# A change to a kernel

A Trainium2 kernel in raw Bass. Each change is traced through the code before it is run; then its result is given, and at the end why.

## The inputs

From the reference program:

~~~python
kernel_name = 'mk_flamingo_gated_d2_seqx_r8_1e4a97'
~~~

The reference program's inputs, by name, type and shape:

~~~text
x: float32 [16, 256, 128]
ctx_1024: float32 [16, 64, 128]
mask_BxS2_if1: int32 [16, 64]
mask_BxS2_ik0: int32 [16, 64]
g_xattn: float32 [2]
g_ffn: float32 [2]
L0_xattn_Wq: float32 [128, 128]
L0_xattn_Wk: float32 [128, 128]
L0_xattn_Wv: float32 [128, 128]
L0_xattn_Wo: float32 [128, 128]
L0_ffn_wqkv: float32 [2, 128, 1536]
L0_ffn_q_scale: float32 [2, 64]
L0_ffn_k_scale: float32 [2, 64]
L0_ffn_wo: float32 [2, 512, 128]
L0_ffn_ln_g: float32 [2, 128]
L0_ffn_ln_b: float32 [2, 128]
L0_ffn_w1: float32 [2, 128, 682]
L0_ffn_b1: float32 [2, 682]
L0_ffn_w2: float32 [2, 341, 128]
L0_ffn_b2: float32 [2, 128]
L1_xattn_Wq: float32 [128, 128]
L1_xattn_bq: float32 [128]
L1_xattn_Wk: float32 [128, 128]
L1_xattn_bk: float32 [128]
L1_xattn_Wv: float32 [128, 128]
L1_xattn_bv: float32 [128]
L1_xattn_Wfc: float32 [128, 128]
L1_xattn_bfc: float32 [128]
L1_ffn_router_w: float32 [8, 128]
L1_ffn_w1: float32 [128, 1536]
L1_ffn_w2: float32 [1536, 128]
~~~

## The kernel

This version passes the check below. Parts that the changes do not touch are left out, as marked.

~~~python
from contextlib import ExitStack
import numpy as np
import concourse.bass as bass
from concourse import mybir
F32 = mybir.dt.float32
F32R = mybir.dt.float32r
BF16 = mybir.dt.bfloat16
I32 = mybir.dt.int32
U32 = mybir.dt.uint32
ALU = mybir.AluOpType
ACT = mybir.ActivationFunctionType
AX_X = mybir.AxisListType.X
P = 128
D = 128
B, S, SC = 16, 256, 64
T = B * S // P
# ... lines 17 to 23 stand in the diff
QK_SCALE = 8
HID = 341
HCH = [128, 128, 85]
# ... lines 27 to 29 left out
UNROLL = 4
AWAY = -2.0e38
PADDED = -1.0e38
def position_tables():
    f = np.float32
    half = np.arange(0, LD, 2, dtype=f)
# ... lines 36 to 43 left out
    cos, sin = np.cos(fr).astype(f), np.sin(fr).astype(f)
    sgn = np.concatenate([-np.ones(LD // 2, f), np.ones(LD // 2, f)])
    c = np.stack([cos * sc * f(QK_SCALE), cos / sc], 1)
    s = np.stack([sin * sc * sgn * f(QK_SCALE), sin / sc * sgn], 1)
    lay = lambda a: a.reshape(UPS, P, 2, LD).transpose(1, 0, 2, 3).reshape(P, -1).astype(f)
    return lay(c), lay(s)
def constants():
    f = np.float32
    p = np.arange(P)
    cos, sin = position_tables()
# ... lines 54 to 60 stand in the diff
    for u in range(UPS):
        for x in range(2):
            w = 2 * u + x
            for slot, kw in enumerate(local_keys(w)):
                off = (kw - w) * WIN if kw is not None else None
                rel = None if off is None else k[None, :] + off - q[:, None]
                bad = np.ones((P, WIN), bool) if rel is None else (rel > 0) | (rel < -WIN)
                m[:, u, x, slot] = np.where(bad, AWAY, 0)
    causal = np.where(k[None, :] > p[:, None], AWAY, 0).astype(f)
    c16 = np.concatenate([np.eye(P, dtype=f), causal, causal, m.reshape(P, -1)], 1)
# ... lines 71 to 73 left out
def after(eng, sem, count):
    if count > 0:
        eng.wait_ge(sem, count)
def settle(eng, totals):
    for sem, count in totals:
        eng.wait_ge(sem, count)
class Shared:
    def __init__(self, nc, a, out, ctx):
        self.nc, self.a, self.out, self.ctx = nc, a, out, ctx
# ... lines 83 to 89 stand in the diff
        self.own = c32[:, P:P + 4]
        self.halves = c32[:, P + 4:P + 6]
        self.iota = c32[:, P + 6:P + 6 + E]
        o, nt = P + 6 + E, UPS * 2 * LD
        self.cos_t, self.sin_t = c32[:, o:o + nt], c32[:, o + nt:o + 2 * nt]
        self.ident16 = c16[:, 0:P]
        self.causal = c16[0:WIN, P:2 * P]
        self.lmask = c16[:, 2 * P:].rearrange("p (u n) -> p u n", u=UPS)
        self.small = sb("small", 64)
        small = self.small
        self.neg_half, self.one = small[:, 0:1], small[:, 1:2]
        self.tg, self.graw = small[:, 2:6], small[:, 6:10]
        self.bq, self.bk = small[:, 10:11], small[:, 11:12]
        self.wq = [sb(f"wq{l}", D) for l in range(2)]
# ... lines 104 to 119 stand in the diff
        return self.ctx.enter_context(self.nc.semaphore(name))
def tok(t, n):
    return t[:, D * n:D * n + D]
def col(v):
    return v.rearrange("(p o) -> p o", o=1)
class Phase:
# ... lines 126 to 129 left out
    def sb(self, label, cols, dt=F32, rows=P):
        return self.mem.enter_context(self.g.nc.sbuf_tensor(f"{self.name}{self.l}_{label}", [rows, cols], dt))
    def many(self, label, n, cols, dt=F32):
        return [self.sb(f"{label}{i}", cols, dt) for i in range(n)]
    def bank(self, label, n=1):
        return self.mem.enter_context(self.g.nc.psum_tensor(f"{self.name}{self.l}_{label}", [P, 512 * n], F32))
# ... lines 136 to 148 left out
def load_mlp_weights(sp, g, l):
    a, bias = g.a, g.a["L0_ffn_b1"][l]
# ... lines 151 to 164 left out
class Norm:
    def __init__(self, g, name):
        self.g = g
        self.s_st, self.s_rs, self.s_nm = (g.sem(f"{name}_{i}") for i in ("stats", "rstd", "norm"))
    def stats(self, v, k, t, src):
        after(v, self.s_nm, k - 1)
        v.bn_stats(t[:, 0:6], src).then_inc(self.s_st, 1)
        v.wait_ge(self.s_st, 2 * k + 1)
        v.bn_aggr(t[:, 6:8], t[:, 0:6]).then_inc(self.s_st, 1)
    def rstd(self, g, k, t):
        g.wait_ge(self.s_st, 2 * k + 2)
        after(g, self.s_nm, k - 1)
        g.tensor_scalar(t[:, 8:9], t[:, 7:8], 1e-5, None, ALU.add).then_inc(self.s_rs, 1)
        g.wait_ge(self.s_rs, 2 * k + 1)
        g.tensor_tensor(t[:, 9:10], t[:, 8:9], self.g.neg_half, ALU.pow).then_inc(self.s_rs, 1)
    def norm(self, v, k, t, dst, src):
        v.wait_ge(self.s_rs, 2 * k + 2)
        v.tensor_scalar(dst, src, t[:, 6:7], t[:, 9:10], ALU.subtract, ALU.mult).then_inc(self.s_nm, 1)
    def totals(self, k):
        return [(self.s_st, 2 * k), (self.s_rs, 2 * k), (self.s_nm, k)]
# ... lines 185 to 204 stand in the diff
    def sync(self, sp):
        g, a = self.g, self.g.a
        for h in range(2):
            sp.dma_start(self.seqs(self.ctx2T)[:, :, h, :], a["ctxT"].rearrange("p (b k) -> p b k", k=SC)).then_inc(self.s_w, 16)
        sp.dma_start(self.maski[0][:, :], a["mask_BxS2_if1"].rearrange("b s -> (b s)").partition_broadcast(P))\
            .then_inc(self.s_mask, 16)
        sp.dma_start(g.bv[:, :], a["L1_xattn_bv"].partition_broadcast(P)).then_inc(self.s_mask, 16)
        sp.wait_ge(self.s_mask, self.n_mask)
# ... lines 213 to 218 stand in the diff
            act.dma_start(self.wv[:, D * l:D * l + D], a[f"L{l}_xattn_WvT"]).then_inc(self.s_w, 16)
        for l in range(2):
            act.dma_start(g.wk[l][:, :], a[f"L{l}_xattn_WkT"]).then_inc(self.s_w, 16)
        act.dma_start(self.maski[1][:, :], a["mask_BxS2_ik0"].rearrange("b s -> (b s)").partition_broadcast(P))\
            .then_inc(self.s_mask, 16)
# ... lines 224 to 239 stand in the diff
        g = self.g
        pe.wait_ge(self.s_w, self.n_w)
        for n in range(B):
            after(pe, self.s_ve, 2 * (n - 3))
            pe.matmul(self.ps_v[n % 4][:, 0:2 * D], self.ctx2T[:, P * n:P * n + P], self.wv[:, :], start=True, stop=True)\
                .then_inc(self.s_vp, 1)
            if n == 3:
                for l in range(2):
                    for i in range(2):
                        m = pe.matmul(self.ps_k[l][:, 512 * i:512 * i + 512].rearrange("p (b k) -> p b k", k=SC), g.wk[l][:, :],
                                      self.seqs(self.ctx2T)[:, B // 2 * i:B // 2 * i + B // 2, 0, :], start=True, stop=True)
                    m.then_inc(self.s_k, 1)
    def vector(self, v):
        g = self.g
        v.wait_ge(self.s_mask, self.n_mask)
        for n in range(B):
            v.wait_ge(self.s_vp, n + 1)
            v.tensor_copy(tok(g.vall[0], n), self.ps_v[n % 4][:, 0:D]).then_inc(self.s_ve, 1)
            v.tensor_tensor(tok(g.vall[1], n), self.ps_v[n % 4][:, D:2 * D], g.bv[:, :], ALU.add).then_inc(self.s_ve, 1)
# ... lines 259 to 304 stand in the diff
        self.ps_x, self.ps_o, self.ps_d, self.ps_w = (self.bank(f"ps{i}") for i in range(4))
# ... lines 306 to 368 stand in the diff
                              start=False, stop=True)
        m.then_inc(self.s_s, 1)
# ... lines 371 to 388 stand in the diff
            m = pe.matmul(self.ps_o[32 * j:32 * j + 32, S * half:S * half + S], self.vblk[b % 2][:, at:at + 32],
                          self.eT[2 * (b % 2) + half][:, S * j:S * j + S], start=True, stop=True)
# ... lines 391 to 400 stand in the diff
            after(pe, self.s_on, 2 * k)
            for t in range(2):
# ... lines 403 to 409 stand in the diff
            pe.wait_ge(self.s_e, 2 * k + 2)
            after(pe, self.s_oc, k)
# ... lines 412 to 445 stand in the diff
            after(pe, self.s_up, k)
# ... lines 447 to 461 stand in the diff
            for t in range(2):
                m = pe.matmul(self.ps_w[:, D * t:D * t + D], self.onT[b % 2][:, P * t:P * t + P], g.wo[l][:, :], start=True, stop=True)
            m.then_inc(self.s_w, 1)
    def scalar_begin(self, act, l):
        pass
    def exponentials(self, act, l, b, half):
        k = B * l + b
        act.wait_ge(self.s_t, 2 * k + half + 1)
        after(act, self.s_o, k - 1)
# ... lines 471 to 516 stand in the diff
            act.wait_ge(self.s_up, b + 1)
            for t in range(2):
                act.activation(tok(g.y, 2 * b + t), tok(g.x, 2 * b + t), ACT.Identity, bias=st[:, 20 + t:21 + t],
                               scale=st[:, 18 + t:19 + t]).then_inc(self.s_yn, 1)
    def statistics(self, v, signal, k, st, src):
        for t in range(2):
            v.bn_stats(st[:, 6 * t:6 * t + 6], src[:, D * t:D * t + D]).then_inc(signal, 1)
        v.wait_ge(signal, 4 * k + 2)
# ... lines 525 to 533 stand in the diff
        if t == 0:
            after(v, self.s_m, k - 1)
        v.tensor_reduce(self.mx[b % 2][:, XH * t:XH * t + XH], self.ps_s[:, :].rearrange("p (h k) -> p h k", k=SC), AX_X, ALU.max,
# ... lines 537 to 543 stand in the diff
            if l:
# ... lines 545 to 554 stand in the diff
            after(v, self.s_nt, k - 1)
            pairs = self.ps_d[:, :].rearrange("p (r c) -> p r c", c=32)
            inv = self.inv[b % 2][:, :].rearrange("p (r e) -> p r e", e=2)
            v.reciprocal(inv, pairs[:, :, 16:18]).then_inc(self.s_on, 1)
            v.wait_ge(self.s_on, 2 * k + 1)
            v.tensor_tensor(self.on[b % 2][:, :].rearrange("p (r e d) -> p r e d", e=2, d=XD),
                            pairs[:, :, 0:16].rearrange("p r (e d) -> p r e d", e=2),
                            inv.unsqueeze(3).broadcast_to([P, XH, 2, XD]), ALU.mult).then_inc(self.s_on, 1)
        b = s
        if 0 <= b < B:
# ... lines 565 to 574 stand in the diff
            self.statistics(v, self.s_yst, b, self.yst[b % 2], g.x[:, S * b:S * b + S])
        b = s
        if 0 <= b < B:
            k, st = B * l + b, self.st[b % 2]
            v.wait_ge(self.s_rs, 2 * k + 2)
            after(v, self.s_x, k - 1)
            for t in range(2):
                v.tensor_scalar(self.h[b % 2][:, P * t:P * t + P], tok(g.x, 2 * b + t), st[:, 12 + 2 * t:13 + 2 * t],
                                st[:, 18 + t:19 + t], ALU.subtract, ALU.mult).then_inc(self.s_nm, 1)
        b = s - 1
# ... lines 585 to 592 stand in the diff
            else:
# ... lines 594 to 613 stand in the diff
        p.tensor_tensor(st[:, 18:20], st[:, 16:18], self.g.neg_half.broadcast_to([P, 2]), ALU.pow).then_inc(signal, 1)
    def gpsimd(self, p, l, s):
        g = self.g
        b = s
        if 0 <= b < B:
# ... lines 619 to 633 stand in the diff
            p.wait_ge(self.s_yst, 4 * b + 4)
            after(p, self.s_yn, 2 * (b - 1))
            self.root(p, self.s_yrs, b, 4, st)
# ... lines 637 to 657 stand in the diff
            p.wait_ge(self.s_kb, min(k + 4, B * l + B))
            if not l:
                after(p, self.s_yrs, 4 * (b - 4))
            for e in range(2):
                src = g.vall[l][SC * e:SC * e + SC, D * b:D * b + D].rearrange("p (r e d) -> p r e d", e=2, d=XD)[:, :, e, :]
                dst = self.vblk[b % 2][SC * e:SC * e + SC, :].rearrange("p (r c) -> p r c", c=32)
                after(p, self.s_vb, 2 * k + e)
                p.tensor_copy(dst[:, :, XD * e:XD * e + XD], src).then_inc(self.s_vb, 1)
def load_shifted(sp, h, s_d, src, n, k):
    r = n % UNROLL
    sp.dma_start(h[r][:, 0:64], src[:, D * n:D * n + 64]).then_inc(s_d[r], 16)
    sp.dma_start(h[r][1:P, 64:D], src[0:P - 1, D * n + 64:D * n + D]).then_inc(s_d[r], 16)
    if n % 2:
        sp.dma_start(h[r][0:1, 64:D], src[P - 1:P, D * n - 64:D * n]).then_inc(s_d[r], 16)
def landed(k):
    return (48 if k % 2 else 32) * (k // UNROLL + 1)
class Local(Phase):
    def __init__(self, g, first=None):
        super().__init__(g, "a")
        self.signals = first.signals if first else [g.sem(f"a_{i}") for i in (
# ... lines 678 to 682 left out
        self.s_d = first.s_d if first else [g.sem(f"a_d{i}") for i in range(UNROLL)]
        self.s_vx = first.s_vx if first else [g.sem(f"a_vx{i}") for i in range(2)]
# ... lines 685 to 689 left out
        self.hT, self.hTr = self.many("hT", UNROLL, D, F32R), self.many("hTr", UNROLL, D, F32R)
# ... lines 691 to 695 left out
        self.kTr = self.many("kTr", 2, LP * S)
        self.vt, self.vx = self.many("vt", UNROLL, INNER), self.many("vx", 2, INNER)
        self.e, self.eT = self.many("e", 2, LP * 2 * P), self.many("eT", 2, LP * 2 * P)
        self.oT = self.many("oT", 2, INNER)
        self.ps_qk, self.ps_s, self.ps_t = self.bank("ps_qk", 2), self.bank("ps_s", 2), self.bank("ps_t", 2)
        self.ps_a, self.ps_b = self.bank("ps_a"), self.bank("ps_b")
        self.close()
    def totals(self, l):
        k = T * (l + 1)
        done = [(self.s_tab, 4 * (l + 1)), (self.s_z, 4 * (l + 1)), (self.s_wh, l + 1), (self.s_wr, l + 1), (self.s_qk, 2 * k),
# ... lines 706 to 717 left out
    def project_h(self, pe, dst, n, lo):
        h, hr = self.hT[n % UNROLL], self.hTr[n % UNROLL]
# ... lines 720 to 722 left out
    def tensor(self, pe, l):
        g, ps_s, ps_t, ps_a, ps_b = self.g, self.ps_s, self.ps_t, self.ps_a, self.ps_b
        pe.wait_ge(self.s_wh, l + 1)
        pe.wait_ge(self.s_wr, l + 1)
        for s in range(T + 8):
            n = s - 5
            if 0 <= n < T:
# ... lines 730 to 733 left out
                for i in range(2):
                    pe.matmul(ps_s[:, 512 * i:512 * i + 512], g.ident16, g.lmask[:, u, :].unsqueeze(1).broadcast_to([P, 2, 2 * P]),
                              start=True, stop=False)
                    for c in range(4):
                        pair, x = 2 * i + c // 2, c % 2
                        at = P * (2 * pair + x)
                        ky = self.kTr[b % 2][:, S * pair:S * pair + S].rearrange("p (w k) -> p w k", k=WIN)
                        own, other = local_keys(2 * u + x)
# ... lines 742 to 768 left out
            if 0 <= n < T:
# ... lines 770 to 776 left out
                for pair in range(LP):
                    for x in range(2):
                        vv = self.vx[b % 2] if 2 * u + x == 2 else self.vt[n % UNROLL]
                        at = P * (2 * pair + x)
# ... lines 781 to 819 left out
    def scalar(self, act, l):
# ... lines 821 to 823 left out
        for s in range(T + 6):
# ... lines 825 to 837 left out
            if 0 <= n < T:
# ... lines 839 to 841 left out
                for i in range(2 * LP):
                    act.activation(self.e[n % 2][:, P * i:P * i + P], self.ps_s[:, P * i:P * i + P], ACT.Exp,
                                   bias=stat[:, i:i + 1], accum_out=stat[:, 8 + i:9 + i]).then_inc(self.s_e, 1)
# ... lines 845 to 878 left out
    def vector(self, v, l):
        g, ps_s, ps_t, ps_qk = self.g, self.ps_s, self.ps_t, self.ps_qk
# ... lines 881 to 891 left out
        for s in range(T + 8):
# ... lines 893 to 924 left out
            if 0 <= n < T:
# ... lines 926 to 928 left out
                for e in range(2):
                    dst = self.qbd[n % 2][LD * e:LD * e + LD, :].rearrange("p (r e q) -> p r e q", e=2, q=WIN)[:, :, e, :]
# ... lines 931 to 937 left out
            if 0 <= n < T:
# ... lines 939 to 942 left out
                for i in range(2):
                    v.wait_ge(self.s_sq, 2 * k + i + 1)
                    at = slice(INNER * i, INNER * i + INNER)
# ... lines 946 to 986 left out
class Mlp(Phase):
    def __init__(self, g, first=None):
# ... lines 989 to 991 left out
        self.s_z, self.s_t, self.s_hc, self.s_g, self.s_a, self.s_y, self.s_yc, self.s_gl, self.s_ac, self.s_up = self.signals
# ... lines 993 to 996 left out
        self.h, self.hn, self.hT = self.many("h", UNROLL, D), self.many("hn", 2, D), self.many("hT", 2, D)
        self.st = self.many("st", 2, 16)
        self.gl, self.act, self.yo = self.many("gl", 2, 3 * P), self.many("act", 2, 3 * P), self.many("yo", 2, D)
        self.ps_x, self.ps_y = [self.bank(f"ps_x{i}") for i in range(2)], [self.bank(f"ps_y{i}") for i in range(2)]
        self.ps_a, self.ps_g = [self.bank(f"ps_a{i}") for i in range(2)], [self.bank(f"ps_g{i}") for i in range(2)]
        self.close()
    def totals(self, l):
        k = T * (l + 1)
        done = [(self.s_z, 4 * (l + 1)), (self.s_gl, 3 * k), (self.s_ac, 3 * k)] + ([(self.s_up, T)] if l else [])
# ... lines 1006 to 1048 left out
    def scalar(self, act, l):
        g = self.g
        act.wait_ge(g.s_mw, g.n_mw * (l + 1))
        for s in range(T + 5):
# ... lines 1053 to 1061 left out
            if 0 <= n < T:
# ... lines 1063 to 1065 left out
                for c, w in enumerate(HCH):
                    act.activation(self.gl[u][0:w, P * c:P * c + P], self.ps_g[u][0:w, P * c:P * c + P], ACT.Gelu,
                                   bias=g.vec[0:w, 5 + c:6 + c]).then_inc(self.s_gl, 1)
    def vector(self, v, l):
# ... lines 1070 to 1072 left out
        for s in range(T + 9):
            n = s - 6
            if 0 <= n < T:
# ... lines 1076 to 1079 left out
                for c, w in enumerate(HCH):
                    at = slice(P * c, P * c + P)
# ... lines 1082 to 1093 left out
            if 0 <= n < T:
# ... lines 1095 to 1097 left out
                dst = self.yo[n % 2][:, :] if l else tok(g.y, n)
# ... lines 1099 to 1119 left out
        self.h, self.hT, self.st = self.many("h", 2, D), self.many("hT", 2, D), self.many("st", 2, 16)
# ... lines 1121 to 1123 left out
        self.ps_y, self.ps_x, self.ps_r = self.bank("ps_y", 2), self.bank("ps_x"), self.bank("ps_r")
# ... lines 1125 to 1394 left out
~~~

## The check

Each version is built for the chip and then run in the instruction-level simulator with its race detector on. The run must end, and the outputs must be finite and agree with the reference within bounds. A version can fail by a data race, a semaphore race, a deadlock, NaN or inf, wrong values, a read of memory that it has not written, or a refusal by the build. The simulator fills memory that was never written with NaN and refuses most reads of bytes that still belong to an earlier tile. The race detector takes semaphore waits and drains, with what follows from them, as order. Queue order serves between TensorE's matmuls and transposes, except in the row-tile case below; on another engine it does not order a compute instruction's write after an earlier compute instruction's read, whatever the distance. It also counts as data races, when nothing orders them, two engines on one PSUM bank and 32-partition quadrant, reads included; two matmuls from different row tiles of one tiling mode into one bank and quadrant; and two Pool instructions in which different Q7 cores both read or both write the same 16 partitions, the cores being counted from each operand's start partition. A wait on an engine's compute instruction covers its earlier compute instructions. Most reads of SBUF or PSUM bytes last written under another tensor's name are refused, padding included.

## Change 1, to the kernel above

~~~diff
--- before.py
+++ after.py
@@ -17,7 +17,7 @@
 UPS = S // P
 XH, XD = 16, 8
 XG = XH // 4
-RING = 4
+RING, STACKS = 4, 5
 LH, LD, WIN = 8, 64, 64
 LP = LH // 2
 INNER = LH * LD
@@ -54,7 +54,8 @@
     own = ((p[:, None] % 32 // XD == np.arange(4)[None, :]) | (p[:, None] == 96)).astype(f)
     half = (p[:, None] // SC == np.arange(2)[None, :]).astype(f)
     iota = np.broadcast_to(np.arange(E, dtype=f), (P, E))
-    c32 = np.concatenate([np.eye(P, dtype=f), own, half, iota, cos, sin], 1)
+    heads = np.concatenate([np.repeat(np.eye(XH, dtype=f), SC, 1), np.ones((XH, XH * SC), f)]).reshape(P, -1)
+    c32 = np.concatenate([np.eye(P, dtype=f), own, half, iota, cos, sin, heads], 1)
     q = p % WIN
     m = np.zeros((P, UPS, 2, 2, WIN), f)
     k = np.arange(WIN)
@@ -83,7 +84,8 @@
         def sb(name, cols, dt=F32, rows=P):
             return ctx.enter_context(nc.sbuf_tensor(name, [rows, cols], dt))
         self.x, self.y, self.y2 = sb("x", T * D), sb("y", T * D), sb("y2", T * D)
-        self.c32 = sb("c32", a["c32"].shape[1])
+        self.n32 = a["c32"].shape[1] - 2 * P
+        self.c32 = sb("c32", self.n32)
         self.c16 = sb("c16", a["c16"].shape[1], BF16)
         c32, c16 = self.c32, self.c16
         self.ident = c32[:, 0:P]
@@ -104,16 +106,17 @@
         self.wk = [sb(f"wk{l}", D) for l in range(2)]
         self.wo = [sb(f"wo{l}", D) for l in range(2)]
         self.bv = sb("bv", D)
-        self.kT = [sb(f"kT{l}", B * SC) for l in range(2)]
         self.vall = [sb(f"vall{l}", B * D) for l in range(2)]
-        self.padrow = [sb(f"padrow{l}", B * SC, F32, 1) for l in range(2)]
         self.bfcr, self.bfc = sb("bfcr", D), sb("bfc", D)
         self.wqkv, self.lwo = sb("wqkv", 3 * INNER), sb("lwo", LP * D)
         self.scl = sb("scl", 4 * LD)
         self.mw1, self.mw2 = sb("mw1", 2 * HID), sb("mw2", 3 * D)
         self.vec = sb("vec", 8)
         self.w1, self.w2, self.rw = sb("w1", CH * P), sb("w2", CH * D), sb("rw", E)
-        self.xq = [nc.dram_tensor(f"x_q{i}", (P, 2 * S), F32).ap() for i in range(RING)]
+        self.xq = [nc.dram_tensor(f"x_q{i}", (P, 2 * S), F32).ap() for i in range(STACKS)]
+        self.xk = [nc.dram_tensor(f"x_k{l}", (2 * P + 1, B * SC), F32).ap() for l in range(2)]
+        self.xc = nc.dram_tensor("x_c", (2 * XH, B * SC), F32).ap()
+        self.s_xk, self.n_xk = ctx.enter_context(nc.semaphore("xk")), 16 * 7
         self.s_aw, self.s_mw, self.s_ew = (ctx.enter_context(nc.semaphore(i)) for i in ("aw", "mw", "ew"))
         self.n_aw, self.n_mw = 16 * 8, 16 * 13
     def sem(self, name):
@@ -185,20 +188,23 @@
 class Setup(Phase):
     def __init__(self, g):
         super().__init__(g, "c")
-        self.s_w, self.s_mask, self.s_load, self.s_clear, self.s_tanh, self.s_c16, self.s_k, self.s_ks, self.s_md, \
-            self.s_vp, self.s_ve = (g.sem(f"c_{i}") for i in ("w", "mask", "load", "clear", "tanh", "c16", "k", "ks", "md",
-                                                               "vp", "ve"))
+        self.s_w, self.s_mask, self.s_load, self.s_clear, self.s_tanh, self.s_c16, self.s_k, self.s_kh, self.s_md, \
+            self.s_vp, self.s_ve, self.s_kr, self.s_hd, self.s_hr = (g.sem(f"c_{i}") for i in ("w", "mask", "load", "clear", "tanh", "c16", "k", "kh", "md",
+                                                               "vp", "ve", "kr", "hd", "hr"))
         self.room()
         self.c16f = self.sb("c16f", g.a["c16"].shape[1])
         self.ctx2T = self.sb("ctx2T", B * P)
         self.wv = self.sb("wv", 2 * D)
         self.maski, self.maskf = self.many("maski", 2, B * SC, I32), self.many("maskf", 2, B * SC)
+        self.kTh, self.kTr, self.kT = self.many("kTh", 2, B * SC, F32R), self.many("kTr", 2, B * SC), self.sb("kT", B * SC)
+        self.padrow = [self.sb(f"padrow{l}", B * SC, F32, 1) for l in range(2)]
+        self.headf, self.head = self.sb("headf", XH * SC, F32, 2 * XH), self.sb("head", XH * SC, F32R, 2 * XH)
         self.ps_k, self.ps_v = [self.bank(f"ps_k{l}", 2) for l in range(2)], [self.bank(f"ps_v{i}") for i in range(4)]
         self.close()
         self.n_w, self.n_mask, self.n_load = 16 * 6, 16 * 4, 16 * 11
     def totals(self):
         return [(self.s_w, self.n_w), (self.s_mask, self.n_mask), (self.s_load, self.n_load), (self.s_clear, 2),
-                (self.s_tanh, 1), (self.s_c16, 1), (self.s_k, 2), (self.s_ks, 2), (self.s_md, 7), (self.s_vp, B),
+                (self.s_tanh, 1), (self.s_c16, 1), (self.s_k, 2), (self.s_kh, 2), (self.s_kr, 2), (self.s_hd, 16), (self.s_hr, 1), (self.g.s_xk, self.g.n_xk), (self.s_md, 8), (self.s_vp, B),
                 (self.s_ve, 2 * B)]
     def seqs(self, t):
         return t[:, :].rearrange("p (b h k) -> p b h k", h=2, k=SC)
@@ -213,6 +219,16 @@
         sp.dma_start(g.x[:, :].rearrange("p (t d) -> p t d", d=D), a["x"].rearrange("b (u p) d -> p (b u) d", p=P))\
             .then_inc(self.s_load, 16)
         sp.dma_start(g.bq, col(a["L1_xattn_bq"])).then_inc(self.s_load, 16)
+        sp.dma_start(self.headf[:, :], a["c32"][:, g.n32:].rearrange("(h a) c -> h a c", h=2 * XH)).then_inc(self.s_hd, 16)
+        for l in range(2):
+            sp.wait_ge(self.s_kh, l + 1)
+            sp.dma_start(g.xk[l][0:P, :], self.kTh[l][:, :].bitcast(F32)).then_inc(g.s_xk, 16)
+            sp.wait_ge(self.s_md, 2 * l + 2)
+            sp.dma_start(g.xk[l][2 * P:2 * P + 1, :], self.padrow[l][:, :]).then_inc(g.s_xk, 16)
+            sp.wait_ge(self.s_kr, l + 1)
+            sp.dma_start(g.xk[l][P:2 * P, :], self.kTr[l][:, :]).then_inc(g.s_xk, 16)
+        sp.wait_ge(self.s_hr, 1)
+        sp.dma_start(g.xc, self.head[:, :].bitcast(F32)).then_inc(g.s_xk, 16)
     def scalar(self, act):
         g, a = self.g, self.g.a
         for l in range(2):
@@ -224,16 +240,17 @@
         act.dma_start(g.bk, col(a["L1_xattn_bk"])).then_inc(self.s_mask, 16)
         act.wait_ge(self.s_mask, self.n_mask)
         act.dma_start(self.c16f[:, :], a["c16"]).then_inc(self.s_load, 16)
-        act.dma_start(g.c32[:, :], a["c32"]).then_inc(self.s_load, 16)
+        act.dma_start(g.c32[:, :], a["c32"][:, 0:g.n32]).then_inc(self.s_load, 16)
         act.dma_start(g.graw[:, 0:2], a["g_xattn"].partition_broadcast(P)).then_inc(self.s_load, 16)
         act.dma_start(g.graw[:, 2:4], a["g_ffn"].partition_broadcast(P)).then_inc(self.s_load, 16)
         act.dma_start(g.bfcr[:, :], a["L1_xattn_bfc"].partition_broadcast(P)).then_inc(self.s_load, 16)
         for l in range(2):
             act.dma_start(g.wq[l][:, :], a[f"L{l}_xattn_WqT"]).then_inc(self.s_load, 16)
             act.dma_start(g.wo[l][:, :], a[f"L{l}_xattn_{('WoT', 'WfcT')[l]}"]).then_inc(self.s_load, 16)
-        for l in range(2):
-            act.wait_ge(self.s_k, l + 1)
-            act.activation(g.kT[l][:, :], self.ps_k[l][:, :], ACT.Identity, bias=g.bk if l else 0.0).then_inc(self.s_ks, 1)
+        act.wait_ge(self.s_k, 1)
+        act.activation(self.kTh[0][:, :], self.ps_k[0][:, :], ACT.Copy).then_inc(self.s_kh, 1)
+        act.wait_ge(self.s_md, 7)
+        act.activation(self.kTh[1][:, :], self.kT[:, :], ACT.Copy).then_inc(self.s_kh, 1)
         act.wait_ge(self.s_load, self.n_load)
         act.activation(g.tg, g.graw, ACT.Tanh).then_inc(self.s_tanh, 1)
     def tensor(self, pe):
@@ -259,46 +276,55 @@
         for l in range(2):
             v.tensor_copy(self.maskf[l][:, :], self.maski[l][:, :]).then_inc(self.s_md, 1)
             v.wait_ge(self.s_md, 1 + 2 * l)
-            v.tensor_scalar(g.padrow[l][:, :], self.maskf[l][0:1, :], 0.0, -1e10 * XD ** 0.5 if l else PADDED,
+            v.tensor_scalar(self.padrow[l][:, :], self.maskf[l][0:1, :], 0.0, -1e10 * XD ** 0.5 if l else PADDED,
                             ALU.is_equal, ALU.mult).then_inc(self.s_md, 1)
+        v.wait_ge(self.s_kh, 1)
+        v.tensor_tensor(self.kTr[0][:, :], self.ps_k[0][:, :], self.kTh[0][:, :], ALU.subtract).then_inc(self.s_kr, 1)
         v.wait_ge(self.s_md, 4)
         v.tensor_scalar(self.maskf[1][:, :], self.maskf[1][:, :], 0.0, None, ALU.not_equal).then_inc(self.s_md, 1)
         v.wait_ge(self.s_md, 5)
-        v.wait_ge(self.s_ks, 2)
-        v.tensor_tensor(g.kT[1][:, :], g.kT[1][:, :], self.maskf[1][:, :], ALU.mult).then_inc(self.s_md, 1)
+        v.wait_ge(self.s_k, 2)
+        v.tensor_scalar(self.kT[:, :], self.ps_k[1][:, :], g.bk, None, ALU.add).then_inc(self.s_md, 1)
+        v.wait_ge(self.s_md, 6)
+        v.tensor_tensor(self.kT[:, :], self.kT[:, :], self.maskf[1][:, :], ALU.mult).then_inc(self.s_md, 1)
+        v.wait_ge(self.s_kh, 2)
+        v.tensor_tensor(self.kTr[1][:, :], self.kT[:, :], self.kTh[1][:, :], ALU.subtract).then_inc(self.s_kr, 1)
         v.wait_ge(self.s_tanh, 1)
         v.tensor_scalar(g.bfc[:, :], g.bfcr[:, :], g.tg[:, 1:2], None, ALU.mult).then_inc(self.s_md, 1)
     def gpsimd(self, p):
         g = self.g
         for t, value in ((g.neg_half, -0.5), (g.one, 1.0)):
             p.memset(t, value).then_inc(self.s_clear, 1)
+        p.wait_ge(self.s_hd, 16)
+        p.tensor_copy(self.head[:, :], self.headf[:, :]).then_inc(self.s_hr, 1)
+        p.wait_ge(self.s_hr, 1)
         p.wait_ge(self.s_load, self.n_load)
         p.tensor_copy(g.c16[:, :], self.c16f[:, :]).then_inc(self.s_c16, 1)
 class Cross(Phase):
-    STEPS = B + 11
+    STEPS = B + 12
     def __init__(self, g, first=None):
         super().__init__(g, "x")
         self.signals = first.signals if first else [g.sem(f"x_{i}") for i in (
-            "z", "kh", "kr", "oh", "src", "st", "rs", "nm", "x", "xc", "q", "qh", "ql", "kb", "vb", "s", "mx", "m", "mc", "t",
+            "z", "src", "st", "rs", "nm", "x", "xc", "q", "qh", "ql", "kb", "vb", "s", "mx", "m", "mc", "t",
             "e", "o", "on", "w", "up", "yst", "yrs", "yn", "oc", "ot", "nt", "nc", "bf")]
-        self.s_z, self.s_kh, self.s_kr, self.s_oh, self.s_src, self.s_st, self.s_rs, self.s_nm, self.s_x, self.s_xc, self.s_q, \
+        self.s_z, self.s_src, self.s_st, self.s_rs, self.s_nm, self.s_x, self.s_xc, self.s_q, \
             self.s_qh, self.s_ql, self.s_kb, self.s_vb, self.s_s, self.s_mx, self.s_m, self.s_mc, self.s_t, self.s_e, self.s_o, \
             self.s_on, self.s_w, self.s_up, self.s_yst, self.s_yrs, self.s_yn, self.s_oc, \
             self.s_ot, self.s_nt, self.s_nc, self.s_bf = self.signals
-        self.s_qd = first.s_qd if first else [g.sem(f"x_qd{i}") for i in range(RING)]
-        self.s_qs = first.s_qs if first else [g.sem(f"x_qs{i}") for i in range(RING)]
-        self.s_md = first.s_md if first else [g.sem(f"x_md{i}") for i in range(RING)]
+        self.s_qd = first.s_qd if first else [g.sem(f"x_qd{i}") for i in range(STACKS)]
+        self.s_qs = first.s_qs if first else [g.sem(f"x_qs{i}") for i in range(STACKS)]
+        self.s_md = first.s_md if first else [g.sem(f"x_md{i}") for i in range(STACKS)]
     def begin(self, l):
         self.room(l)
         self.ksrc = self.sb("ksrc", XG * B * SC)
-        self.stack, self.kblk = self.many("stack", RING, XG * S, F32R), self.many("kblk", RING, XG * S, F32R)
+        self.stacks, self.kblks = self.sb("stack", STACKS * XG * S, F32R), self.sb("kblk", RING * XG * S, F32R)
+        self.stack, self.kblk = ([t[:, XG * S * i:XG * S * i + XG * S] for i in range(n)] for t, n in ((self.stacks, STACKS), (self.kblks, RING)))
         self.st, self.yst = self.many("st", 2, 20), self.many("yst", 2, 24)
         self.h, self.hT = self.many("h", 2, S), self.many("hT", 2, S)
         self.q = self.many("q", 2, 2 * S, F32R)
         self.mx, self.mT = self.many("mx", 2, 2 * XH), self.many("mT", 2, S, F32R)
         self.vblk = self.many("vblk", 2, XH // 2 * 32)
         self.eT = self.many("eT", 4, 4 * S)
-        self.kTh, self.kTr, self.oneh = self.eT[0][:, :].bitcast(F32R), self.eT[1], self.eT[2][0:XH, :].bitcast(F32R)
         self.od, self.inv = self.many("od", 2, 2 * S), self.many("inv", 2, 2 * XH)
         self.on, self.onT = self.many("on", 2, S), self.many("onT", 2, S)
         self.ps_s, self.ps_t = self.bank("ps_s", 2), self.bank("ps_t", 2)
@@ -306,63 +332,62 @@
         self.close()
     def totals(self, l):
         k = B * (l + 1)
-        done = [(self.s_z, (RING + 4) * (l + 1)), (self.s_kh, l + 1), (self.s_kr, l + 1), (self.s_oh, l + 1),
-                (self.s_src, self.n_src * (l + 1)), (self.s_st, 4 * k), (self.s_rs, 2 * k), (self.s_nm, 2 * k), (self.s_vb, 2 * k),
+        done = [(self.s_z, 4 * (l + 1)), (self.s_src, 16 * (5 + RING) * (l + 1)), (self.s_st, 4 * k), (self.s_rs, 2 * k), (self.s_nm, 2 * k), (self.s_vb, 2 * k),
                 (self.s_s, 2 * k), (self.s_mx, 2 * k), (self.s_t, 2 * k), (self.s_e, 2 * k), (self.s_on, 2 * k),
                 (self.s_yst, 4 * B), (self.s_yrs, 4 * B), (self.s_yn, 2 * B)] + ([(self.s_bf, B)] if l else [])
         done += [(s, k) for s in (self.s_x, self.s_xc, self.s_q, self.s_qh, self.s_ql, self.s_kb, self.s_m, self.s_mc,
                                   self.s_o, self.s_w, self.s_up, self.s_oc, self.s_ot, self.s_nt, self.s_nc)]
-        done += [(s, 48 * ((k - 1 - i) // RING + 1)) for i, s in enumerate(self.s_qd)]
-        done += [(s, 16 * ((k - 1 - i) // RING + 1)) for i, s in enumerate(self.s_qs)]
-        return done + [(s, 16 * ((k - 1 - i) // RING + 1)) for i, s in enumerate(self.s_md)]
-    n_src = 16 * (4 * 4 + RING)
+        done += [(s, 48 * ((k - 1 - i) // STACKS + 1)) for i, s in enumerate(self.s_qd)]
+        done += [(s, 16 * ((k - 1 - i) // STACKS + 1)) for i, s in enumerate(self.s_qs)]
+        return done + [(s, 16 * ((k - 1 - i) // STACKS + 1)) for i, s in enumerate(self.s_md)]
     def sync_begin(self, sp, l):
-        sp.wait_ge(self.s_kh, l + 1)
-        sp.wait_ge(self.s_kr, l + 1)
-        for j in range(XG):
-            at, rows = slice(B * SC * j, B * SC * j + B * SC), slice(32 * j, 32 * j + 32)
-            sp.dma_start(self.ksrc[0:32, at], self.eT[0][rows, :]).then_inc(self.s_src, 16)
-            sp.dma_start(self.ksrc[32:64, at], self.kTr[rows, :]).then_inc(self.s_src, 16)
-            sp.dma_start(self.ksrc[64:96, at], self.eT[0][rows, :]).then_inc(self.s_src, 16)
-            sp.dma_start(self.ksrc[96:97, at], self.g.padrow[l][:, :]).then_inc(self.s_src, 16)
-        sp.wait_ge(self.s_oh, l + 1)
+        g = self.g
+        sp.wait_ge(g.s_xk, g.n_xk)
+        for i in range(3):
+            src = g.xk[l][P * (i % 2):P * (i % 2) + P, :].rearrange("(j r) c -> r j c", j=XG)
+            sp.dma_start(self.ksrc[32 * i:32 * i + 32, :].rearrange("r (j c) -> r j c", j=XG), src).then_inc(self.s_src, 16)
+        pad = g.xk[l][2 * P:2 * P + 1, :].unsqueeze(1).broadcast_to([1, XG, B * SC])
+        sp.dma_start(self.ksrc[96:97, :].rearrange("r (j c) -> r j c", j=XG), pad).then_inc(self.s_src, 16)
+        ones = g.xc[XH:XH + 1, :].unsqueeze(1).broadcast_to([1, STACKS, XG * S])
+        sp.dma_start(self.stacks[96:97, :].rearrange("r (i c) -> r i c", i=STACKS).bitcast(F32), ones).then_inc(self.s_src, 16)
         for t in self.kblk:
-            sp.dma_start(t[97:97 + XH, :].bitcast(F32), self.eT[2][0:XH, :]).then_inc(self.s_src, 16)
+            sp.dma_start(t[97:97 + XH, :].bitcast(F32), g.xc[0:XH, :]).then_inc(self.s_src, 16)
     def sync(self, sp, l, s):
-        b = s - 4
-        if 0 <= b < B:
-            k = B * l + b
-            sp.wait_ge(self.s_mc, k + 1)
-            dst = self.stack[k % RING][97:97 + XH, :].rearrange("r (j c) -> r j c", j=XG)
-            src = self.mT[b % 2][0:XH, :].unsqueeze(1).broadcast_to([XH, XG, S])
-            sp.dma_start(dst.bitcast(F32), src.bitcast(F32)).then_inc(self.s_md[k % RING], 16)
         b = s - 2
         if 0 <= b < B:
             k = B * l + b
-            r, rows = k % RING, self.g.xq[k % RING]
-            after(sp, self.s_t, 2 * (k - RING + 1))
-            sp.wait_ge(self.s_qs[r], 16 * (k // RING + 1))
+            r, rows = k % STACKS, self.g.xq[k % STACKS]
+            after(sp, self.s_t, 2 * (k - STACKS + 1))
+            sp.wait_ge(self.s_qs[r], 16 * (k // STACKS + 1))
             for i in range(3):
                 src = rows[:, S * (i // 2):S * (i // 2) + S].rearrange("(j r) c -> r j c", j=XG)
                 dst = self.stack[r][32 * i:32 * i + 32, :].rearrange("r (j c) -> r j c", j=XG)
                 sp.dma_start(dst.bitcast(F32), src).then_inc(self.s_qd[r], 16)
+        b = s - 5
+        if 0 <= b < B:
+            k = B * l + b
+            sp.wait_ge(self.s_mc, k + 1)
+            dst = self.stack[k % STACKS][97:97 + XH, :].rearrange("r (j c) -> r j c", j=XG)
+            src = self.mT[b % 2][0:XH, :].unsqueeze(1).broadcast_to([XH, XG, S])
+            sp.dma_start(dst.bitcast(F32), src.bitcast(F32)).then_inc(self.s_md[k % STACKS], 16)
         b = s - 1
         if 0 <= b < B:
             k = B * l + b
-            r = k % RING
-            after(sp, self.s_qd[r], 48 * (k // RING))
+            r = k % STACKS
+            after(sp, self.s_qd[r], 48 * (k // STACKS))
             sp.wait_ge(self.s_qh, k + 1)
             sp.wait_ge(self.s_ql, k + 1)
             sp.dma_start(self.g.xq[r], self.q[b % 2][:, :].bitcast(F32)).then_inc(self.s_qs[r], 16)
     def scores(self, pe, l, b, t):
         k = B * l + b
         if t == 0:
-            pe.wait_ge(self.s_qd[k % RING], 48 * (k // RING + 1))
+            pe.wait_ge(self.s_src, 16 * (5 + RING) * (l + 1))
+            pe.wait_ge(self.s_qd[k % STACKS], 48 * (k // STACKS + 1))
             pe.wait_ge(self.s_kb, k + 1)
         after(pe, self.s_mx, 2 * k + t)
         for j in range(XG):
             at = slice(S * j, S * j + S)
-            m = pe.matmul(self.ps_s[:, at], self.stack[k % RING][0:97, S * j + P * t:S * j + P * t + P], self.kblk[k % RING][0:97, at],
+            m = pe.matmul(self.ps_s[:, at], self.stack[k % STACKS][0:97, S * j + P * t:S * j + P * t + P], self.kblk[k % RING][0:97, at],
                           start=True, stop=bool(l or t))
             if not l and t == 0:
                 m = pe.matmul(self.ps_s[:, at], self.g.ident16[0:SC, :], self.g.causal[:, 0:SC].unsqueeze(1).broadcast_to([SC, 4, SC]),
@@ -371,18 +396,17 @@
     def shifted_scores(self, pe, l, b, half):
         k = B * l + b
         if half == 0:
-            pe.wait_ge(self.s_md[k % RING], 16 * (k // RING + 1))
+            pe.wait_ge(self.s_md[k % STACKS], 16 * (k // STACKS + 1))
         after(pe, self.s_e, 2 * k + half)
         for i in range(4):
             j, dst = 2 * half + i // 2, self.ps_t[:, S * i:S * i + S]
             at = S * j + P * (i % 2)
-            m = pe.matmul(dst, self.kblk[k % RING][0:113, at:at + P], self.stack[k % RING][0:113, S * j:S * j + S], start=True, stop=bool(l))
+            m = pe.matmul(dst, self.kblk[k % RING][0:113, at:at + P], self.stack[k % STACKS][0:113, S * j:S * j + S], start=True, stop=bool(l))
             if not l:
                 m = pe.matmul(dst[:, 0:SC], self.g.causal, self.g.ident16[0:SC, 0:SC], start=False, stop=True)
         m.then_inc(self.s_t, 1)
     def tensor_begin(self, pe, l):
-        pe.wait_ge(self.s_src, self.n_src * (l + 1))
-        pe.wait_ge(self.s_z, (RING + 4) * (l + 1))
+        pass
     def values(self, pe, b, half):
         for j in range(4):
             at = 32 * (4 * half + j)
@@ -391,10 +415,20 @@
         return m
     def tensor(self, pe, l, s):
         g = self.g
-        b = s - 3
+        b = s - 4
         if 0 <= b < B:
             self.scores(pe, l, b, 0)
-        b = s - 7
+        b = s - 5
+        if 0 <= b < B:
+            k = B * l + b
+            pe.wait_ge(self.s_mx, 2 * k + 2)
+            pe.wait_ge(self.s_qh, min(k + 4, B * l + B))
+            pe.wait_ge(self.s_ql, min(k + 4, B * l + B))
+            after(pe, self.s_mc, k)
+            for t in range(2):
+                m = pe.transpose(self.ps_x[0:XH, S + P * t:S + P * t + P], self.mx[b % 2][:, XH * t:XH * t + XH], g.ident)
+            m.then_inc(self.s_m, 1)
+        b = s - 8
         if 0 <= b < B:
             k = B * l + b
             pe.wait_ge(self.s_oc, k + 1)
@@ -403,7 +437,7 @@
                 for i in range(2):
                     m = pe.transpose(self.ps_d[:, S * t + P * i:S * t + P * i + P], self.od[b % 2][:, S * i + P * t:S * i + P * t + P], g.ident)
             m.then_inc(self.s_ot, 1)
-        b = s - 6
+        b = s - 7
         if 0 <= b < B:
             k = B * l + b
             pe.wait_ge(self.s_vb, 2 * k + 2)
@@ -412,34 +446,24 @@
             self.values(pe, b, 0)
         b = s - 4
         if 0 <= b < B:
-            k = B * l + b
-            pe.wait_ge(self.s_mx, 2 * k + 2)
-            pe.wait_ge(self.s_qh, min(k + 3, B * l + B))
-            pe.wait_ge(self.s_ql, min(k + 3, B * l + B))
-            after(pe, self.s_mc, k)
-            for t in range(2):
-                m = pe.transpose(self.ps_x[0:XH, S + P * t:S + P * t + P], self.mx[b % 2][:, XH * t:XH * t + XH], g.ident)
-            m.then_inc(self.s_m, 1)
-        b = s - 3
-        if 0 <= b < B:
             self.scores(pe, l, b, 1)
-        b = s - 5
-        if 0 <= b < B:
-            self.shifted_scores(pe, l, b, 0)
-        b = s - 6
-        if 0 <= b < B:
-            self.values(pe, b, 1).then_inc(self.s_o, 1)
         b = s - 1
         if 0 <= b < B:
             k = B * l + b
             pe.wait_ge(self.s_nm, 2 * k + 2)
             after(pe, self.s_qh, k)
             after(pe, self.s_ql, k)
-            after(pe, self.s_mc, k - 2)
+            after(pe, self.s_mc, k - 3)
             for t in range(2):
                 m = pe.transpose(self.ps_x[:, P * t:P * t + P], self.h[b % 2][:, P * t:P * t + P], g.ident)
             m.then_inc(self.s_x, 1)
-        b = s - 8
+        b = s - 6
+        if 0 <= b < B:
+            self.shifted_scores(pe, l, b, 0)
+        b = s - 7
+        if 0 <= b < B:
+            self.values(pe, b, 1).then_inc(self.s_o, 1)
+        b = s - 9
         if 0 <= b < B:
             k = B * l + b
             pe.wait_ge(self.s_on, 2 * k + 2)
@@ -447,15 +471,15 @@
             for t in range(2):
                 m = pe.transpose(self.ps_w[:, S + P * t:S + P * t + P], self.on[b % 2][:, P * t:P * t + P], g.ident)
             m.then_inc(self.s_nt, 1)
-        b = s - 5
-        if 0 <= b < B:
-            self.shifted_scores(pe, l, b, 1)
         b = s - 1
         if 0 <= b < B:
             k = B * l + b
             pe.wait_ge(self.s_xc, k + 1)
             pe.matmul(self.ps_x[:, 0:S], g.wq[l][:, :], self.hT[b % 2][:, :], start=True, stop=True).then_inc(self.s_q, 1)
-        b = s - 8
+        b = s - 6
+        if 0 <= b < B:
+            self.shifted_scores(pe, l, b, 1)
+        b = s - 9
         if 0 <= b < B:
             k = B * l + b
             pe.wait_ge(self.s_nc, k + 1)
@@ -471,46 +495,46 @@
         act.activation(self.eT[2 * (b % 2) + half][:, :], self.ps_t[:, :], ACT.Exp, scale=XD ** -0.5).then_inc(self.s_e, 1)
     def scalar(self, act, l, s):
         g = self.g
-        b = s - 4
+        b = s - 5
         if 0 <= b < B:
             k = B * l + b
             act.wait_ge(self.s_m, k + 1)
-            i = (k - 2) % RING
-            after(act, self.s_md[i], 16 * ((k - 2) // RING + 1) if k > 1 else 0)
+            i = (k - 2) % STACKS
+            after(act, self.s_md[i], 16 * ((k - 2) // STACKS + 1) if k > 1 else 0)
             act.activation(self.mT[b % 2][0:XH, :], self.ps_x[0:XH, S:2 * S], ACT.Copy).then_inc(self.s_mc, 1)
-        b = s - 5
+        b = s - 1
+        if 0 <= b < B:
+            k = B * l + b
+            act.wait_ge(self.s_x, k + 1)
+            after(act, self.s_q, k - 1)
+            act.activation(self.hT[b % 2][:, :], self.ps_x[:, 0:S], ACT.Copy).then_inc(self.s_xc, 1)
+        b = s - 6
         if 0 <= b < B:
             self.exponentials(act, l, b, 0)
-        b = s - 6
+        b = s - 7
         if 0 <= b < B:
             k = B * l + b
             act.wait_ge(self.s_o, k + 1)
             after(act, self.s_ot, k - 1)
             act.activation(self.od[b % 2][:, :], self.ps_o[:, :], ACT.Copy).then_inc(self.s_oc, 1)
-        b = s - 1
-        if 0 <= b < B:
-            k = B * l + b
-            act.wait_ge(self.s_x, k + 1)
-            after(act, self.s_q, k - 1)
-            act.activation(self.hT[b % 2][:, :], self.ps_x[:, 0:S], ACT.Copy).then_inc(self.s_xc, 1)
-        b = s - 8
+        b = s - 9
         if 0 <= b < B:
             k = B * l + b
             act.wait_ge(self.s_nt, k + 1)
             after(act, self.s_w, k - 1)
             act.activation(self.onT[b % 2][:, :], self.ps_w[:, S:2 * S], ACT.Copy).then_inc(self.s_nc, 1)
-        b = s - 5
-        if 0 <= b < B:
-            self.exponentials(act, l, b, 1)
         b = s - 1
         if 0 <= b < B:
             k = B * l + b
             act.wait_ge(self.s_q, k + 1)
             after(act, self.s_ql, k - 1)
-            i = (k - 2) % RING
-            after(act, self.s_qs[i], 16 * ((k - 2) // RING + 1) if k > 1 else 0)
+            i = (k - 2) % STACKS
+            after(act, self.s_qs[i], 16 * ((k - 2) // STACKS + 1) if k > 1 else 0)
             act.activation(self.q[b % 2][:, 0:S], self.ps_x[:, 0:S], ACT.Identity, bias=g.bq if l else 0.0).then_inc(self.s_qh, 1)
-        b = s - 10
+        b = s - 6
+        if 0 <= b < B:
+            self.exponentials(act, l, b, 1)
+        b = s - 11
         if not l and 0 <= b < B:
             st = self.yst[b % 2]
             act.wait_ge(self.s_yrs, 4 * b + 4)
@@ -525,9 +549,7 @@
         for t in range(2):
             v.bn_aggr(st[:, 12 + 2 * t:14 + 2 * t], st[:, 6 * t:6 * t + 6]).then_inc(signal, 1)
     def vector_begin(self, v, l):
-        v.tensor_copy(self.kTh, self.g.kT[l][:, :]).then_inc(self.s_kh, 1)
-        v.wait_ge(self.s_kh, l + 1)
-        v.tensor_tensor(self.kTr[:, :], self.g.kT[l][:, :], self.kTh, ALU.subtract).then_inc(self.s_kr, 1)
+        pass
     def maxima(self, v, l, b, t):
         k = B * l + b
         v.wait_ge(self.s_s, 2 * k + t + 1)
@@ -537,7 +559,7 @@
                         negate=True).then_inc(self.s_mx, 1)
     def vector(self, v, l, s):
         g = self.g
-        b = s - 9
+        b = s - 10
         if 0 <= b < B:
             k = B * l + b
             v.wait_ge(self.s_w, k + 1)
@@ -545,10 +567,10 @@
                 v.wait_ge(self.s_bf, b + 1)
             v.scalar_tensor_tensor(out=g.x[:, S * b:S * b + S], in0=self.ps_w[:, 0:S], scalar=g.tg[:, l:l + 1],
                                    in1=g.x[:, S * b:S * b + S], op0=ALU.mult, op1=ALU.add).then_inc(self.s_up, 1)
-        b = s - 3
+        b = s - 4
         if 0 <= b < B:
             self.maxima(v, l, b, 0)
-        b = s - 7
+        b = s - 8
         if 0 <= b < B:
             k = B * l + b
             v.wait_ge(self.s_ot, k + 1)
@@ -565,10 +587,10 @@
             k = B * l + b
             after(v, self.s_nm, 2 * (k - 1))
             self.statistics(v, self.s_st, k, self.st[b % 2], g.x[:, S * b:S * b + S])
-        b = s - 3
+        b = s - 4
         if 0 <= b < B:
             self.maxima(v, l, b, 1)
-        b = s - 9
+        b = s - 10
         if not l and 0 <= b < B:
             v.wait_ge(self.s_up, b + 1)
             after(v, self.s_yn, 2 * (b - 1))
@@ -585,8 +607,8 @@
         if 0 <= b < B:
             k = B * l + b
             v.wait_ge(self.s_qh, k + 1)
-            i = (k - 2) % RING
-            after(v, self.s_qs[i], 16 * ((k - 2) // RING + 1) if k > 1 else 0)
+            i = (k - 2) % STACKS
+            after(v, self.s_qs[i], 16 * ((k - 2) // STACKS + 1) if k > 1 else 0)
             if l:
                 v.scalar_tensor_tensor(out=self.q[b % 2][:, S:2 * S], in0=self.ps_x[:, 0:S], scalar=g.bq,
                                        in1=self.q[b % 2][:, 0:S], op0=ALU.add, op1=ALU.subtract).then_inc(self.s_ql, 1)
@@ -594,20 +616,13 @@
                 v.tensor_tensor(self.q[b % 2][:, S:2 * S], self.ps_x[:, 0:S], self.q[b % 2][:, 0:S], ALU.subtract)\
                     .then_inc(self.s_ql, 1)
     def gpsimd_begin(self, p, l):
-        for t in self.stack:
-            p.memset(t[96:97, :].bitcast(F32), 1.0).then_inc(self.s_z, 1)
-        p.wait_ge(self.s_z, (RING + 4) * l + RING)
         for t in self.vblk:
             p.memset(t[:, :], 0.0).then_inc(self.s_z, 1)
-        p.tensor_copy(self.oneh.rearrange("p (h k) -> p h k", k=SC),
-                      self.g.ident[0:XH, 0:XH].unsqueeze(2).broadcast_to([XH, XH, SC])).then_inc(self.s_oh, 1)
-        p.wait_ge(self.s_z, (RING + 4) * l + RING + 2)
-        p.wait_ge(self.s_oh, l + 1)
+        p.wait_ge(self.s_z, 4 * l + 2)
         for t in self.vblk:
             p.tensor_copy(t[:, :].rearrange("p (r c) -> p r c", c=32)[:, :, 16:18],
                           self.g.halves.unsqueeze(1).broadcast_to([P, XH // 2, 2])).then_inc(self.s_z, 1)
-        p.wait_ge(self.s_z, (RING + 4) * (l + 1))
-        p.wait_ge(self.s_src, self.n_src * (l + 1))
+        p.wait_ge(self.s_z, 4 * (l + 1))
     def root(self, p, signal, k, each, st):
         p.tensor_scalar(st[:, 16:18], st[:, 13:16:2], 1e-5, None, ALU.add).then_inc(signal, 1)
         p.wait_ge(signal, each * k + 1)
@@ -619,15 +634,15 @@
             k = B * l + b
             p.wait_ge(self.s_st, 4 * k + 4)
             after(p, self.s_nm, 2 * (k - 1))
-            after(p, self.s_vb, 2 * (k - 5))
+            after(p, self.s_vb, 2 * (k - 6))
             self.root(p, self.s_rs, k, 2, self.st[b % 2])
         b = s - 2
         if l and 0 <= b < B:
-            p.wait_ge(self.s_vb, 2 * (B + max(b - 3, 0)))
+            p.wait_ge(self.s_vb, 2 * (B + max(b - 4, 0)))
             p.wait_ge(self.s_nm, 2 * (B + b) + 2)
             x = g.x[:, S * b:S * b + S].rearrange("p (t d) -> p t d", d=D)
             p.tensor_tensor(x, x, g.bfc[:, :].unsqueeze(1).broadcast_to([P, 2, D]), ALU.add).then_inc(self.s_bf, 1)
-        b = s - 10
+        b = s - 11
         if not l and 0 <= b < B:
             st = self.yst[b % 2]
             p.wait_ge(self.s_vb, 2 * min(b + 5, B))
@@ -637,21 +652,22 @@
             p.tensor_scalar(st[:, 22:24], st[:, 12:15:2], -1.0, None, ALU.mult).then_inc(self.s_yrs, 1)
             p.wait_ge(self.s_yrs, 4 * b + 3)
             p.tensor_tensor(st[:, 20:22], st[:, 22:24], st[:, 18:20], ALU.mult).then_inc(self.s_yrs, 1)
-        b = s - 2
+        b = s - 3
         if 0 <= b < B:
             k = B * l + b
             after(p, self.s_t, 2 * (k - RING + 1))
+            p.wait_ge(self.s_src, 16 * (5 + RING) * (l + 1))
             after(p, self.s_vb, 2 * (B * l + max(b - 3, 0)))
-            p.wait_ge(self.s_rs, 2 * min(k + 3, B * l + B))
+            p.wait_ge(self.s_rs, 2 * min(k + 4, B * l + B))
             if l:
-                p.wait_ge(self.s_bf, b + 1)
+                p.wait_ge(self.s_bf, min(b + 2, B))
             else:
                 after(p, self.s_yrs, 4 * (b - 7))
             kb = self.kblk[k % RING][0:97, :].rearrange("p (j h k) -> p j h k", h=4, k=SC)
             src = self.ksrc[0:97, :].rearrange("p (j b k) -> p j b k", j=XG, k=SC)[:, :, b, :]
             p.tensor_tensor(kb, src.unsqueeze(2).broadcast_to([97, XG, 4, SC]),
                             g.own[0:97, :].unsqueeze(1).unsqueeze(3).broadcast_to([97, XG, 4, SC]), ALU.mult).then_inc(self.s_kb, 1)
-        b = s - 5
+        b = s - 6
         if 0 <= b < B:
             k = B * l + b
             after(p, self.s_o, k - 1)
~~~

### Trace

**Step 1. Inventory, in diff order.**
- `STACKS = 5` is added beside `RING = 4`.
- `c32` gains 256 host columns, `heads`.
- Shared: `n32` sizes SBUF `c32`. `kT` and `padrow` leave. DRAM `xk`, `xc`, a fifth `xq` and semaphore `xk` (112) arrive.
- Setup: names kh, kr, hd, hr; buffers `kTh`, `kTr`, `kT`, `padrow`, `headf`, `head`; new totals.
- Setup queues: sync loads `headf` and makes seven stores; ACT and Vector split K; Pool rounds `head`.
- Cross: `STEPS` B+12. One tensor `stacks` (5 slots) and one `kblks` (4). Signals kh, kr, oh go. `sync_begin` fills ksrc, the ones row and one-hot rows from DRAM.
- Stages from kb on move one step later, except that the q path stays. Orders on sync, PE and ACT change. Pool wait constants change.

**Step 2. Names and counts.** Setup creates 14 semaphores and unpacks 14, in the same order. Cross lists 30 names and unpacks 30; `src` follows `z` on both sides. The `xk` increments are three stores per layer plus `xc`, so 7*16 = 112 = `n_xk`. `s_load` has 2 on sync and 5+4 on ACT: 11. `s_md` has 4, then 5, 6, 7 and `bfc` 8, equal to the total. `s_src` has 3+1+1+4 = 9 DMAs, and 16*(5+RING) = 144.

**Step 3. The `heads` layout.** It is [32,1024], reshaped to [128,256], so row h occupies rows 4h..4h+3. The load takes `"(h a) c -> h a c"`, [32,4,256], into `headf[:, :]`, [32,1024]. Elements come in the right order and count 32768 on both sides. Are unlike shapes accepted? The Trainium skill does not say; this stays a residual build risk. Rows 0..15 are one-hot over 64-column heads, as the removed `oneh` copy made, and row 16 is ones.

**Step 4. Setup order.** ACT waits `s_k` 1, reads `ps_k[0]` and raises kh 1. Vector waits kh 1 before reading the same banks, so there is no two-engine bank access. Vector waits `s_k` 2, and alone reads `ps_k[1]`. `g.bk` is covered by its `s_mask` wait (4 DMAs). Then kT: md 6, wait 6, multiply, md 7; ACT waits 7, kh 2; Vector waits 2, kr 2. Is there a cycle with tanh? ACT reaches `s_load` after kh 2, and sync issued its loads before its waits, so no. Each stored buffer has its wait: kTh by kh, padrow by md 2 and 4, kTr by kr, head by hr. Banks: 4 for ps_k, 4 for ps_v, eight in all.

**Step 5. DRAM to Cross.** `sp.wait_ge(g.s_xk, g.n_xk)` precedes the reads, so all landed. The skill's DMA page wants the full completion count before a dependent DMA, and 112 is the full count. The `i % 2` rows give hi, lo, hi, as before. The ones source broadcasts to [1,5,1024], matching stacks' 5*1024. Pool's first ksrc read waits 144*(l+1). PE scores do too, ahead of row 96 and kblk rows 97..112. vblk readiness lost its PE wait on `s_z`: Pool waits `s_z` 4(l+1), and PE waits `s_vb` before values, which closes that.

**Step 6. The stack ring.** Load k waits `s_t` 2(k-4): shifted scores of k-5 done, the slot's former user. k=5 waits 2, k=20 waits 32. The md store for k comes later on sync, so it inherits that. Store k waits `s_qd[r]` 48*(k//5), the loads of k-5. Totals (k-1-i)//5+1 for k=16: residue 0 gives 4, residue 1 gives 3; right. q is rewritten after the store of k-2 at its new residue, and mT likewise. kblk uses ring 4: kb k waits `s_t` 2(k-3), index k-4.

**Step 7. Deadlock, middle step s=10.** Sync: load 8 needs t of 3 (PE step 9) and store 8 (step 9); md 5 needs mc 5; store 9 needs qh and ql 9. PE: scores 6 needs load 6 (step 8) and kb 6 (step 9). m 5 needs mx 5 (step 9) and qh 9 items, index 8 (step 9). ot 2 needs oc 2 (step 9). values 3 needs vb and e of 3 (step 9). h 9 needs mc 6 items, index 5, on ACT at step 10 after m 5. shifted 4 needs md 4 (step 9). ACT runs mc, xc, exp0, oc, nc, qh, exp1; PE produces m, x, shifted0, o, nt, q, shifted1 in the same order. No cycle.

First trips: m 0 at step 5 waits qh 4, raised at step 4. Last: m 15 at step 20 waits the cap 16. The last stage, b=15 at s=26, is inside 28 steps.

**Step 8. Bank ps_x.** It holds h and q in columns 0..255 and m in 256..511. m at step s waits qh and ql through index s-2, the last readers. h at s-1 waits mc of s-5 (`k - 3` items). The q matmul waits xc. Vector's ql waits qh. All neighbours are ordered, the tail by the caps. ps_w: nt waits `s_up` k, w waits nc. ps_t: shifted waits `s_e` 2k+half.

**Step 9. Pool cores.** The vblk copy with e=1 starts at partition 64 on cores 0..3, so it must be ordered against start-0 instructions that also read, or also write, any of its partitions 64..127. At step s vb has finished index s-7, s-6 items. Root waits 2(k-6) with k=s: equal. bf has b=s-2 and b-4: equal. yrs has b=s-11 and b+5: equal. kb has b=s-3 and b-3: equal. Conversely, vb at b=s-6 waits kb k+4, index s-3, this step's kb, which follows root, bf and yrs. In the tail `s_yrs` 4*(b-4) covers index b-5 = s-11. kb waits rs k+4 (index s), bf b+2 (index s-2) and yrs b-7 (index s-11). Every constant moved correctly.

**Step 10. Two-slot buffers.** eT waits `s_o` k-1, mx `s_m` k-1, od `s_ot` k-1, and on `s_nt` k-1; each names index k-2. yst waits yn 2(b-1), raised a step earlier.

**Step 11. Space and values.** Shared SBUF falls by 16 KiB and Cross grows by 4 KiB. Setup's new buffers take 36 KiB per partition; its private total, about 65 KiB, stays below Cross's roughly 88. K's hi/lo split computes the former expression.

**Step 12. Weighing.** No race, cycle or unwritten read appears. The riskiest new access is PE's read of stack row 96, now DMA-filled; `pe.wait_ge(self.s_src, 16 * (5 + RING) * (l + 1))` closes it. What remains is the unlike-shape `headf` DMA and the unseen glue. The forecast is a pass.

Verdict before the run: it passes the check (chance of passing: 77 in 100).

### Result

The version passed the check.

## Why change 1 passed

A near version failed with a data race:

~~~text
RaceCondition: Single-core race (core 0)
READ(c0_head) without proper synchronization with prior op WRITE(c0_head) which is Pool instruction #8, but this READ is only synchronized with Pool instructions through #7. The current op is SDMA packets on HWDGE queue of SP (qSPDynamicHW) engines 0,1,2,3,4,5,6,7,8,9,10,11,12,13,14,15 (#13 on engine 0).
Prior Instruction I-20372 :  PL TensorCopy wait:S[c_hd]>=16 out=[dt.float32r@c0_head_set:[[1024, 32], [1, 1024]]] in=[dt.float32@c0_headf_set:[[1024, 32], [1, 1024]]]  update:S[c_hr]++1
[cut]
~~~

From that version to this one:

~~~diff
--- before.py
+++ after.py
@@ -299,7 +299,4 @@
         p.tensor_copy(self.head[:, :], self.headf[:, :]).then_inc(self.s_hr, 1)
         p.wait_ge(self.s_hr, 1)
-        p.wait_ge(self.s_hd, 16)
-        p.tensor_copy(self.head[:, :], self.headf[:, :]).then_inc(self.s_hr, 1)
-        p.wait_ge(self.s_hr, 1)
         p.wait_ge(self.s_load, self.n_load)
         p.tensor_copy(g.c16[:, :], self.c16f[:, :]).then_inc(self.s_c16, 1)
~~~

The easiest place to break is the one-hot block's route to DRAM. Pool rounds it with `p.tensor_copy(self.head[:, :], self.headf[:, :]).then_inc(self.s_hr, 1)`. SP waits `sp.wait_ge(self.s_hr, 1)` and then stores it with `sp.dma_start(g.xc, self.head[:, :].bitcast(F32))`. There is one copy and one increment, so a count of 1 means that the only write of `head` has completed. The total `(self.s_hr, 1)` agrees.

The near version issued the same copy twice. Both passed `self.s_hd` at 16, and each raised `s_hr`. SP's threshold of 1 was met by the first copy, so its store could read `head` while the second copy wrote it. The message says this: the SP read is "only synchronized with Pool instructions through #7", while the write of `c0_head` is "Pool instruction #8", I-20372. Pool's own wait on `s_hr` at 1 orders nothing for SP after the second copy.

The rule comes from the code's counts and the message: a wait covers writes only up to the increment that it counts. The rest of the new route has full counts: `g.s_xk` at 112 before Cross reads the DRAM, and `s_src` at 144 per layer before PE and Pool use the rows.

On a chip. No chip run of this version is shown, and a pass in the simulator leaves that open.

The trace in hindsight. The forecast was right. Step 4 decided it with "head by hr", though in three words and without counting the writers of `head`, which is one here. Steps 5, 6 and 9 close the DRAM route, the ring of five and the Pool core order; their numbers recount correctly.

Step 4 also says "sync issued its loads before its waits". SP's `sp.wait_ge(self.s_mask, self.n_mask)` stands before both of its `s_load` DMAs. The conclusion survives: the four mask DMAs are two on SP ahead of that wait and two on ACT ahead of ACT's own.

Step 3's doubt about the unlike shapes of the `headf` DMA is settled for the build and the simulator. Step 12's unseen glue gave no fault.

To carry over. When data passes through a staging buffer to a DMA store on another queue, count every write of that buffer and its increments against the store's wait: a repeated write leaves a threshold of 1 covering only the first.
